# Start-up ordering between the first normalised tiles' stores and the neighbour gathers in a two-layer graph kernel

A Trainium2 kernel in raw Bass, reviewed for correctness before it was run.

## The reference

~~~python
import numpy as np
import jax
import jax.numpy as jnp
def _softmax(x, axis=-1):
    return jax.nn.softmax(x, axis=axis)
def _gelu(x):
    return jax.nn.gelu(x, approximate=True)
def _silu(x):
    return jax.nn.silu(x)
def _sigmoid(x):
    return jax.nn.sigmoid(x)
def _layernorm(x, axis=-1, eps=1e-5):
    m = jnp.mean(x, axis=axis, keepdims=True)
    v = jnp.var(x, axis=axis, keepdims=True)
    return (x - m) / jnp.sqrt(v + eps)
def _scatter_add(tgt, idx, src, axis=0):
    return tgt.at[idx].add(src)
def _segment_sum(src, seg, n):
    return jax.ops.segment_sum(src, seg, n)
kernel_name = 'mk_adj_preln_d2_adj_256_de66d6'
def setup_inputs(seed: int = 0):
    np.random.seed(seed)
    _w = jnp.asarray
    def _rec_inputs():
        import jax
        import jax.numpy as jnp
        _gk = jax.random.key(seed)
        x = -0.0005146 + 1 * jax.random.normal(jax.random.fold_in(_gk, 1), (8, 2048, 256), jnp.float32)
        _w = (1.0 + jnp.arange(2048, dtype=jnp.float32)) ** -0.5
        _w = _w / _w.mean()
        _pij = jnp.clip(0.015625 * _w[:, None] * _w[None, :], 0.0, 1.0)
        _a = jax.random.uniform(jax.random.fold_in(_gk, 2), (8, 2048, 2048)) < _pij
        adj = _a.astype(jnp.int32)
        return x, adj
    x, adj = _rec_inputs()
    def _L0_gnn_setup():
        import jax, jax.numpy as jnp
        import numpy as np
        B, N, C, OUT, S = (4, 2048, 256, 256, 25)
        DENSITY = 0.008
        key = jax.random.key(seed)
        kA, kX, kW = jax.random.split(key, 3)
        A = jax.random.bernoulli(kA, DENSITY, (B, N, N)).astype(jnp.int32)
        X = jax.random.normal(kX, (B, N, C), dtype=jnp.float32)
        W = jax.random.normal(kW, (2 * C, OUT), dtype=jnp.float32) * np.float32(1.0 / np.sqrt(2 * C))
        b = jnp.zeros((OUT,), dtype=jnp.float32)
        return {'A': A, 'X': X, 'W': W, 'b': b}
    _L0_gnn_all = _L0_gnn_setup()
    _L0_gnn_in = {k: v for k, v in _L0_gnn_all.items() if k in ('W', 'b', )}
    del _L0_gnn_all
    def _L1_gnn_setup():
        import jax, jax.numpy as jnp
        import numpy as np
        NEG_BIG = -9000000000000000.0
        ALPHA = 0.2
        key = jax.random.key(seed)
        k1, k2, k3, k4 = jax.random.split(key, 4)
        B, N, Fin, Fout = (8, 2048, 256, 256)
        h = jax.random.normal(k1, (B, N, Fin), dtype=jnp.float32)
        adj = jax.random.randint(k2, (B, N, N), 0, 2, dtype=jnp.int32)
        limW = 1.414 * np.sqrt(6.0 / (Fin + Fout))
        W = jax.random.uniform(k3, (Fin, Fout), jnp.float32, -limW, limW)
        lima = 1.414 * np.sqrt(6.0 / (2 * Fout + 1))
        a = jax.random.uniform(k4, (2 * Fout, 1), jnp.float32, -lima, lima)
        return {'h': h, 'adj': adj, 'W': W, 'a': a}
    _L1_gnn_all = _L1_gnn_setup()
    _L1_gnn_in = {k: v for k, v in _L1_gnn_all.items() if k in ('W', 'a', )}
    del _L1_gnn_all
    return {
        "x": x,
        "adj": adj,
        "L0_gnn_W": _L0_gnn_in["W"],
        "L0_gnn_b": _L0_gnn_in["b"],
        "L1_gnn_W": _L1_gnn_in["W"],
        "L1_gnn_a": _L1_gnn_in["a"],
    }
def reference(x, adj, L0_gnn_W, L0_gnn_b, L1_gnn_W, L1_gnn_a):
    import jax
    import jax.numpy as jnp
    def _L0_gnn_ref(A, X, W, b):
        import jax, jax.numpy as jnp
        import numpy as np
        B, N, C, OUT, S = (4, 2048, 256, 256, 25)
        DENSITY = 0.008
        mask = A != 0
        neg_inf = jnp.float32(-jnp.inf)
        pri = -jnp.arange(N, dtype=jnp.float32)
        scores = jnp.where(mask, pri, neg_inf)
        vals, idx = jax.lax.top_k(scores, S)
        valid = vals > neg_inf
        feats = jax.vmap(lambda x, i: x[i])(X, idx)
        feats = jnp.where(valid[..., None], feats, neg_inf)
        agg = feats.max(axis=2)
        degree = mask.sum(axis=-1)
        agg = jnp.where((degree <= S)[..., None], jnp.maximum(agg, 0.0), agg)
        h = jnp.concatenate([X, agg], axis=-1)
        out = jax.nn.relu(jnp.einsum('bnf,fo->bno', h, W) + b)
        return out
    def _L1_gnn_ref(h, adj, W, a):
        import jax, jax.numpy as jnp
        import numpy as np
        NEG_BIG = -9000000000000000.0
        ALPHA = 0.2
        Fout = W.shape[1]
        wh = jnp.einsum('bni,io->bno', h, W)
        a1 = a[:Fout, 0]
        a2 = a[Fout:, 0]
        s1 = wh @ a1
        s2 = wh @ a2
        e = jax.nn.leaky_relu(s1[:, :, None] + s2[:, None, :], negative_slope=ALPHA)
        e = jnp.where(adj > 0, e, NEG_BIG)
        attention = jax.nn.softmax(e, axis=2)
        h_prime = jnp.einsum('bmn,bno->bmo', attention, wh)
        return h_prime
    h = jnp.maximum(_layernorm(x, axis=-1), 0.0)
    x = x + _L0_gnn_ref(adj, h, L0_gnn_W, L0_gnn_b)
    h = jnp.maximum(_layernorm(x, axis=-1), 0.0)
    x = x + _L1_gnn_ref(h, adj, L1_gnn_W, L1_gnn_a)
    return x
_drawn_inputs = setup_inputs
def setup_inputs(seed=0):
    import zlib
    import numpy as np
    out = dict(_drawn_inputs(seed))
    spreads = {'L0_gnn_b': (0.0, 0.1)}
    factors = {}
    for name, (base, spread) in spreads.items():
        noise = np.random.default_rng([zlib.crc32(name.encode()), seed]).standard_normal(out[name].shape)
        drawn = base * np.exp(spread * noise) if base else spread * noise
        out[name] = jnp.asarray(drawn.astype(out[name].dtype))
    for name, factor in factors.items():
        out[name] = (out[name] * factor).astype(out[name].dtype)
    return out
~~~

## The kernel before

This version failed with a data race:

~~~text
RaceCondition: Single-core race (core 0)
WRITE(rows) without proper synchronization with prior op READ(rows) that updates h_stored1 to 144, but this WRITE only waited on h_stored1 >= 128. Both are SDMA packets (numbered per (queue, engine) ring, over the whole run, in the order their producers registered them): prior is packets on HWDGE queue of Activation (qActDynamicHW) engines 0,1,2,3,4,5,6,7,8,9,10,11,12,13,14,15 (#17 on engine 0); current is packets on SWDGE queue 0 (qPoolDynamic) engines 0,1,2,3,4,5,6,7,8,9,10,11,12,13,14,15 (#42 on engine 0): different DMA queues, and nothing but a waited semaphore orders packets across queues [cut]
Prior Instruction I-3414 : ACT DMACopy wait:S[h_made]>=18 out=[dt.float32@table_set+557312:[[256, 128], [1, 256]]] in=[dt.float32@rows_set+10752:[[12800, 128], [1, 256]]] queue=qActDynamicHW mode=Copy oob_is_err=True cce_op=AluOpType.bypass single_packet=False ant_dge_precooked=True  update:S[h_stored1]+=16
Current Instruction I-757 :  PL DMACopy out=[dt.float32@rows_set+10752:[[12800, 128], [1, 256]]] in=[dt.float32@table_set:[[256, 6147], [1, 256]], dt.uint32@picks_set+42:[[50, 128], [1, 1]], R[Pool_last_index_755]] queue=qPoolDynamic mode=Copy oob_is_err=True cce_op=AluOpType.bypass single_packet=False ant_dge_precooked=False  update:S[rows_loaded1]+=16
~~~

~~~python
from contextlib import ExitStack
import concourse.bass as bass
from concourse import mybir
P = 128
GRAPHS, NODES, CH = 8, 2048, 256
PICKS = 25
TILES_PER_GRAPH = NODES // P
TILES = GRAPHS * TILES_PER_GRAPH
TABLE_ROWS = NODES + 1
TABLE_GRAPHS = 3
ZERO_RUN = (TABLE_GRAPHS - 1) * TABLE_ROWS * CH // P
ROUNDS = (PICKS + 7) // 8
GROUP = 8
GROUPS = NODES // GROUP
TOP = 8 * ROUNDS
NORM_LEAD, UPDATE_LAG, ATTEND_LAG, RESULT_LAG = 18, 2, 18, 19
LN_EPS = 1e-5
NEWTON_STEPS = 3
ROOT_GUESS = 0x5F3759DF
LEAKY_SLOPE = 0.2
NEG_BIG = -9e15
CHUNKS = NODES // 512
PHASES = [
    (0, 2, "np", "np"),
    (2, 4, "npu", "npu"),
    (4, 18, "npu", "npu"),
    (18, 20, "npua", "npuar"),
    (20, 110, "npuar", "npuar"),
    (110, 128, "puar", "puar"),
    (128, 130, "uar", "uar"),
    (130, 146, "ar", "ar"),
    (146, 148, "r", ""),
]
def run_steps(eng, body):
    for first, end, even, odd in PHASES:
        if end - first == 2:
            body(first, 0, even)
            body(first + 1, 1, odd)
            continue
        with eng.Fori(0, (end - first) // 2) as pair:
            body(pair * 2 + first, 0, even)
            body(pair * 2 + (first + 1), 1, odd)
def wait(eng, sem, count):
    if not isinstance(count, int) or count > 0:
        eng.wait_ge(sem, count)
def hold(eng, sem, count):
    eng.wait_ge(sem, count)
    eng.nop(nofuse=True)
def in_slot(tile, slot):
    return (tile - slot) // 2 + 1
def graph_layers(nc, x, adj, w0, b0, w1, a1, out):
    fp32, bf16 = mybir.dt.float32, mybir.dt.bfloat16
    i32, u32 = mybir.dt.int32, mybir.dt.uint32
    ALU = mybir.AluOpType
    ACT = mybir.ActivationFunctionType
    AX = mybir.AxisListType
    x_rows = x.rearrange("g n c -> (g n) c")
    adj_rows = adj.rearrange("g n m -> (g n) m")
    out_rows = out.rearrange("g n c -> (g n) c")
    table = nc.dram_tensor("table", [TABLE_GRAPHS * TABLE_ROWS, CH], fp32, kind="Internal").ap()
    x1_rows = nc.dram_tensor("x1_rows", [GRAPHS * NODES, CH], fp32, kind="Internal").ap()
    def tile_rows(rows, tile):
        return rows[bass.ds(tile * P, P), :]
    def table_tile(tile):
        graph_slot = tile // TILES_PER_GRAPH % TABLE_GRAPHS
        return table[bass.ds(graph_slot * TABLE_ROWS + tile % TILES_PER_GRAPH * P, P), :]
    with ExitStack() as ctx:
        def sb(name, shape, dt=fp32):
            return ctx.enter_context(nc.sbuf_tensor(name, shape, dt))
        def ps(name, shape, dt=fp32):
            return ctx.enter_context(nc.psum_tensor(name, shape, dt))
        def sem(name):
            return ctx.enter_context(nc.semaphore(name))
        def sem2(name):
            return [sem(f"{name}{i}") for i in range(2)]
        ident = sb("ident", [P, P])
        ident_b = sb("ident_b", [P, P], bf16)
        ones = sb("ones", [P, P])
        byte_w = sb("byte_w", [P, P // GROUP], bf16)
        group_base = sb("group_base", [P, GROUPS])
        group_bits = sb("group_bits", [P, TOP, GROUP], i32)
        group_off = sb("group_off", [P, TOP, GROUP], i32)
        table_base = sb("table_base", [P, 9])
        w0_sb = sb("w0_sb", [P, 4, CH])
        b0_sb = sb("b0_sb", [1, CH])
        w1s = sb("w1s", [P, 2, CH + 1])
        wa = sb("wa", [P, 4])
        w2_bc = sb("w2_bc", [P, 2, P])
        ln_stats = sb("ln_stats", [P, NORM_LEAD, 6])
        ln_mv = sb("ln_mv", [P, NORM_LEAD, 2])
        ln_var = sb("ln_var", [P, NORM_LEAD])
        ln_root = sb("ln_root", [P, NORM_LEAD])
        ln_err = sb("ln_err", [P, NORM_LEAD])
        ln_scale = sb("ln_scale", [P, 2, 2])
        ln_shift = sb("ln_shift", [P, 2, 2])
        first_scale = sb("first_scale", [P, NORM_LEAD])
        first_shift = sb("first_shift", [P, NORM_LEAD])
        x_norm = sb("x_norm", [P, 2, CH])
        h_out = sb("h_out", [P, 2, CH])
        adj_pick = sb("adj_pick", [P, NODES], i32)
        is_nbr = sb("is_nbr", [P, NODES], bf16)
        is_nbr_t = sb("is_nbr_t", [P, TILES_PER_GRAPH, P], bf16)
        group_val = sb("group_val", [P, 2, GROUPS])
        top_val = sb("top_val", [P, TOP])
        top_int = sb("top_int", [P, TOP], i32)
        top_col = sb("top_col", [P, TOP], i32)
        nbr_bits = sb("nbr_bits", [P, TOP, GROUP], i32)
        col_keys = sb("col_keys", [P, TOP, GROUP])
        keys = sb("keys", [P, 2, TOP * GROUP])
        top_keys = sb("top_keys", [P, TOP])
        picks = sb("picks", [P, 2, PICKS], u32)
        rows = sb("rows", [P, 2, PICKS * CH])
        x_upd = sb("x_upd", [P, 2, CH])
        h_upd = sb("h_upd", [P, 2, CH])
        agg = sb("agg", [P, CH])
        ha_t = sb("ha_t", [P, 4, P])
        x1 = sb("x1", [P, 2, CH])
        h2 = sb("h2", [P, CH])
        h2_t = sb("h2_t", [P, 2, P])
        wh = sb("wh", [P, 2 * TILES_PER_GRAPH, CH + 1])
        s1 = sb("s1", [P, 2 * TILES_PER_GRAPH])
        s2 = sb("s2", [P, 2 * NODES])
        adj_att = sb("adj_att", [P, NODES], i32)
        off_mask = sb("off_mask", [P, NODES], bf16)
        s2_cur = sb("s2_cur", [P, NODES])
        row_max = sb("row_max", [P, 1])
        s1_cur = sb("s1_cur", [P, 2])
        e = sb("e", [P, 2, NODES])
        neg_pre = sb("neg_pre", [P, 1])
        neg_max = sb("neg_max", [P, 2])
        prob_t = sb("prob_t", [P, CHUNKS, 4, P])
        inv_sum = sb("inv_sum", [P, 1])
        x1_att = sb("x1_att", [P, 2, CH])
        result = sb("result", [P, 2, CH])
        zeros = wh[:].rearrange("p t c -> p (t c)")[:, 0:ZERO_RUN]
        first_x = rows[:, 0, 0:NORM_LEAD * CH].rearrange("p (t c) -> p t c", c=CH)
        first_h = rows[:, 1, 0:NORM_LEAD * CH].rearrange("p (t c) -> p t c", c=CH)
        a_bc, a_prod = e[:, 0, 0:2 * CH], e[:, 0, 2 * CH:3 * CH]
        ident_zero = e[:, 1, 0:P]
        group_base_i = adj_pick[:, 0:GROUPS]
        table_base_i = adj_pick[:, GROUPS:GROUPS + 9]
        update_ps = ps("update_ps", [P, 512])
        y_ps, wh_ps, s2_ps = update_ps[:, 0:CH], update_ps[:, 0:CH + 1], update_ps[:, CH + 128:CH + 256]
        nbr_ps = [ps(f"nbr_ps{i}", [P, 8, P], bf16) for i in range(2)]
        byte_ps = ps("byte_ps", [P, 512])
        pt_ps = [ps(f"pt_ps{i}", [P, 4, P]) for i in range(2)]
        att_ps = ps("att_ps", [P, 512])
        weights_loaded, x_first_loaded = sem("weights_loaded"), [sem(f"x_first_loaded{i}") for i in range(3)]
        pool_made, dve_consts_made, wa_made = sem("pool_made"), sem("dve_consts_made"), sem("wa_made")
        ident_made, first_shift_made = sem("ident_made"), sem("first_shift_made")
        zeros_made, zero_stored = sem("zeros_made"), sem("zero_stored")
        x_norm_loaded, adj_pick_loaded, x_upd_loaded = sem2("x_norm_loaded"), sem("adj_pick_loaded"), sem2("x_upd_loaded")
        h_upd_loaded, adj_att_loaded, x1_att_loaded = sem2("h_upd_loaded"), sem("adj_att_loaded"), sem2("x1_att_loaded")
        rows_loaded = sem2("rows_loaded")
        h_stored, x1_stored, result_stored = sem2("h_stored"), sem2("x1_stored"), sem2("result_stored")
        dve_done = sem("dve_done")
        ln_shift_made, h_made = sem("ln_shift_made"), sem("h_made")
        nbr_made, nbr_ps_made, nbr_t_made, byte_made = sem("nbr_made"), sem("nbr_ps_made"), sem("nbr_t_made"), sem("byte_made")
        vals_made, picks_made = sem("vals_made"), sem("picks_made")
        agg_made, ha_ps_made, ha_t_made, y_made = sem("agg_made"), sem("ha_ps_made"), sem("ha_t_made"), sem("y_made")
        x1_made, h2_made, h2_ps_made, h2_t_made = sem("x1_made"), sem("h2_made"), sem("h2_ps_made"), sem("h2_t_made")
        wh_ps_made, s2_made = sem("wh_ps_made"), sem("s2_made")
        s2_cur_made, mask_made, masked_made = sem("s2_cur_made"), sem("mask_made"), sem("masked_made")
        pre_made, neg_max_made, prob_made = sem("pre_made"), sem("neg_max_made"), sem("prob_made")
        pt_ps_made, pt_made, att_made = sem("pt_ps_made"), sem("pt_made"), sem("att_made")
        result_made = sem("result_made")
        block = ctx.enter_context(nc.Block())
        @block.sync
        def _(sp):
            third = NORM_LEAD // 3
            for i, loaded in enumerate(x_first_loaded):
                sp.dma_start(first_x[:, i * third:(i + 1) * third, :],
                             x_rows[i * third * P:(i + 1) * third * P, :].rearrange("(t p) c -> p t c", p=P)
                             ).then_inc(loaded, 16)
            sp.dma_start(w1s[:, :, 0:CH], w1.rearrange("(k p) o -> p k o", p=P)).then_inc(weights_loaded, 16)
            sp.dma_start(a_bc, a1.rearrange("n a -> a n").broadcast_to([P, 2 * CH])).then_inc(weights_loaded, 16)
            sp.dma_start(w0_sb[:], w0.rearrange("(k p) o -> p k o", p=P)).then_inc(weights_loaded, 16)
            sp.dma_start(b0_sb[:], b0.rearrange("(a n) -> a n", a=1)).then_inc(weights_loaded, 16)
            sp.wait_ge(zeros_made, 1)
            sp.dma_start(table[NODES:TABLE_ROWS, :], zeros[0:1, 0:CH]).then_inc(zero_stored, 16)
            others = table[TABLE_ROWS:TABLE_GRAPHS * TABLE_ROWS, :].rearrange("r c -> (r c)")
            sp.dma_start(others.rearrange("(p f) -> p f", p=P), zeros).then_inc(zero_stored, 16)
            def step(k, slot, stages):
                nrm, upd, att = k + NORM_LEAD, k - UPDATE_LAG, k - ATTEND_LAG
                if "p" in stages:
                    if isinstance(k, int) and k == 0:
                        sp.wait_ge(dve_consts_made, 2)
                    wait(sp, nbr_made, k)
                    sp.dma_start(adj_pick[:], tile_rows(adj_rows, k)).then_inc(adj_pick_loaded, 16)
                if "a" in stages:
                    wait(sp, mask_made, att)
                    sp.dma_start(adj_att[:], tile_rows(adj_rows, att)).then_inc(adj_att_loaded, 16)
                if "u" in stages:
                    wait(sp, x1_made, upd - 1)
                    sp.dma_start(x_upd[:, slot, :], tile_rows(x_rows, upd)).then_inc(x_upd_loaded[slot], 16)
                    wait(sp, ha_ps_made, upd - 1)
                    wait(sp, h_stored[slot], in_slot(upd, slot) * 16)
                    sp.dma_start(h_upd[:, slot, :], table_tile(upd)).then_inc(h_upd_loaded[slot], 16)
                if "a" in stages:
                    wait(sp, result_made, att - 1)
                    wait(sp, x1_stored[slot], in_slot(att, slot) * 16)
                    sp.dma_start(x1_att[:, slot, :], tile_rows(x1_rows, att)).then_inc(x1_att_loaded[slot], 16)
                if "n" in stages:
                    wait(sp, h_made, nrm - 1)
                    sp.dma_start(x_norm[:, slot, :], tile_rows(x_rows, nrm)).then_inc(x_norm_loaded[slot], 16)
            run_steps(sp, step)
            for stored in (*h_stored, *x1_stored, *result_stored):
                sp.wait_ge(stored, TILES // 2 * 16)
            sp.wait_ge(zero_stored, 32)
        @block.gpsimd
        def _(pool):
            pool.memset(ident_zero, 0.0).then_inc(pool_made, 1)
            pool.memset(ones[:], 1.0).then_inc(pool_made, 1)
            pool.memset(byte_w[:], 0.0).then_inc(pool_made, 1)
            pool.iota(group_base_i, [[-GROUPS, GROUPS]], base=GROUPS * GROUPS, channel_multiplier=0).then_inc(pool_made, 1)
            pool.iota(table_base_i, [[0, 3], [TABLE_ROWS, TABLE_GRAPHS]], base=NODES,
                      channel_multiplier=0).then_inc(pool_made, 1)
            pool.iota(group_off[:], [[0, TOP], [1, GROUP]], base=0, channel_multiplier=0).then_inc(pool_made, 1)
            for o in range(GROUP):
                pool.memset(group_bits[:, :, o:o + 1], 1 << (GROUP - 1 - o)).then_inc(pool_made, 1)
            pool.wait_ge(pool_made, 14)
            pool.affine_select(out=ident[:], in_=ident_zero, compare_op=ALU.not_equal, fill=1.0, base=0,
                               pattern=[[-1, P]], channel_multiplier=1).then_inc(pool_made, 1)
            for o in range(GROUP):
                pool.affine_select(out=byte_w[:], in_=byte_w[:], compare_op=ALU.not_equal,
                                   fill=float(1 << (GROUP - 1 - o)), base=-o,
                                   pattern=[[-GROUP, P // GROUP]], channel_multiplier=1).then_inc(pool_made, 1)
                pool.wait_ge(pool_made, 16 + o)
            pool.wait_ge(zero_stored, 32)
            def step(k, slot, stages):
                if "p" in stages:
                    graph = k // TILES_PER_GRAPH
                    for stored in h_stored:
                        pool.wait_ge(stored, (graph + 1) * (TILES_PER_GRAPH // 2 * 16))
                    wait(pool, agg_made, k - 1)
                    hold(pool, picks_made, k + 1)
                    for i in range(PICKS):
                        pool.indirect_dma_start(
                            out=rows[:, slot, i * CH:(i + 1) * CH], out_offset=None, in_=table,
                            in_offset=bass.IndirectOffsetOnAxis(ap=picks[:, slot, i:i + 1], axis=0),
                        ).then_inc(rows_loaded[slot], 16)
            run_steps(pool, step)
        @block.vector
        def _(dve):
            done = [0]
            def own(instruction):
                instruction.then_inc(dve_done, 1)
                done[0] += 1
                dve.wait_ge(dve_done, done[0])
            def restart():
                dve.sem_clear(dve_done)
                done[0] = 0
            def largest(top, values):
                for n in range(ROUNDS):
                    eight = top[:, 8 * n:8 * n + 8]
                    own(dve.max(eight, values[:, n % 2, :]))
                    if n < ROUNDS - 1:
                        own(dve.match_replace(values[:, 1 - n % 2, :], eight, values[:, n % 2, :], 0.0))
            def norm_scale(scale, columns):
                var, root, err = ln_var[:, columns], ln_root[:, columns], ln_err[:, columns]
                own(dve.tensor_scalar(var, ln_mv[:, columns, 1], LN_EPS, None, ALU.add))
                own(dve.tensor_scalar(root.bitcast(i32), var.bitcast(i32), -0.5, float(ROOT_GUESS), ALU.mult, ALU.add))
                for i in range(NEWTON_STEPS):
                    own(dve.tensor_tensor(err, root, root, ALU.mult))
                    own(dve.scalar_tensor_tensor(err, err, -0.5, var, ALU.mult, ALU.mult))
                    own(dve.scalar_tensor_tensor(scale if i == NEWTON_STEPS - 1 else root, err, 1.5, root,
                                                 ALU.add, ALU.mult))
            dve.memset(zeros, 0.0).then_inc(zeros_made, 1)
            for tile in range(NORM_LEAD):
                if tile % (NORM_LEAD // 3) == 0:
                    dve.wait_ge(x_first_loaded[tile // (NORM_LEAD // 3)], 16)
                last = dve.bn_stats(ln_stats[:, tile, :], first_x[:, tile, :])
            own(last)
            for tile in range(NORM_LEAD):
                last = dve.bn_aggr(ln_mv[:, tile, :], ln_stats[:, tile, :])
            own(last)
            norm_scale(first_scale[:], slice(0, NORM_LEAD))
            dve.scalar_tensor_tensor(first_shift[:], ln_mv[:, :, 0], -1.0, first_scale[:], ALU.mult,
                                     ALU.mult).then_inc(first_shift_made, 1)
            dve.wait_ge(pool_made, 23)
            dve.tensor_copy(group_base[:], group_base_i).then_inc(dve_consts_made, 1)
            dve.tensor_copy(table_base[:], table_base_i).then_inc(dve_consts_made, 1)
            dve.tensor_copy(ident_b[:], ident[:]).then_inc(dve_consts_made, 1)
            dve.wait_ge(weights_loaded, 64)
            for half in range(2):
                for k in range(2):
                    n = 2 * half + k
                    own(dve.tensor_tensor(a_prod, w1s[:, k, 0:CH], a_bc[:, half * CH:(half + 1) * CH], ALU.mult))
                    own(dve.tensor_reduce(out=wa[:, n:n + 1], in_=a_prod, axis=AX.X, op=ALU.add))
            for k in range(2):
                dve.tensor_copy(w1s[:, k, CH:CH + 1], wa[:, k:k + 1]).then_inc(dve_consts_made, 1)
                dve.tensor_scalar(w2_bc[:, k, :], ones[:], wa[:, 2 + k:3 + k], None,
                                  ALU.mult).then_inc(dve_consts_made, 1)
            dve.wait_ge(zero_stored, 32)
            dve.memset(wh[:, :, CH:CH + 1], 1.0).then_inc(dve_consts_made, 1)
            dve.wait_ge(dve_consts_made, 8)
            def step(k, slot, stages):
                nrm, upd, att, res = k + NORM_LEAD, k - UPDATE_LAG, k - ATTEND_LAG, k - RESULT_LAG
                restart()
                if "p" in stages:
                    wait(dve, nbr_ps_made, k * 2)
                    dve.wait_ge(adj_pick_loaded, (k + 1) * 16)
                    dve.tensor_scalar(is_nbr[:], adj_pick[:], 0, None, ALU.not_equal).then_inc(nbr_made, 1)
                if "a" in stages:
                    dve.wait_ge(adj_att_loaded, (att + 1) * 16)
                    dve.tensor_scalar(off_mask[:], adj_att[:], 0, NEG_BIG, ALU.is_le,
                                      ALU.mult).then_inc(mask_made, 1)
                    dve.wait_ge(mask_made, att + 1)
                    wait(dve, pt_ps_made, (att - 1) * CHUNKS)
                    hold(dve, s2_cur_made, att + 1)
                    dve.tensor_tensor_reduce(out=e[:, slot, :], in0=s2_cur[:], in1=off_mask[:], scale=1.0,
                                             scalar=-3.0e38, op0=ALU.add, op1=ALU.max,
                                             accum_out=row_max[:]).then_inc(masked_made, 1)
                if "u" in stages:
                    dve.wait_ge(rows_loaded[slot], in_slot(upd, slot) * (PICKS * 16))
                    wait(dve, ha_ps_made, upd)
                    dve.tensor_reduce(out=agg[:], in_=rows[:, slot, :].rearrange("p (k c) -> p c k", c=CH),
                                      axis=AX.X, op=ALU.max).then_inc(agg_made, 1)
                if "r" in stages:
                    dve.wait_ge(att_made, res + 1)
                    own(dve.reciprocal(inv_sum[:], att_ps[:, CH:CH + 1]))
                    dve.wait_ge(x1_att_loaded[1 - slot], in_slot(res, 1 - slot) * 16)
                    wait(dve, result_stored[1 - slot], (in_slot(res, 1 - slot) - 1) * 16)
                    dve.scalar_tensor_tensor(result[:, 1 - slot, :], att_ps[:, 0:CH], inv_sum[:],
                                             x1_att[:, 1 - slot, :], ALU.mult, ALU.add).then_inc(result_made, 1)
                if "a" in stages:
                    dve.wait_ge(masked_made, att + 1)
                    dve.wait_ge(pre_made, att + 1)
                    own(dve.tensor_scalar(neg_pre[:], row_max[:], s1_cur[:, slot:slot + 1], -1.0, ALU.add, ALU.mult))
                    dve.scalar_tensor_tensor(e[:, slot, :], e[:, slot, :], LEAKY_SLOPE, e[:, slot, :], ALU.mult, ALU.max)
                    wait(dve, prob_made, att - 1)
                    dve.scalar_tensor_tensor(neg_max[:, slot:slot + 1], neg_pre[:], LEAKY_SLOPE, neg_pre[:], ALU.mult,
                                             ALU.min).then_inc(neg_max_made, 1)
                if "p" in stages:
                    dve.wait_ge(byte_made, k + 1)
                    own(dve.scalar_tensor_tensor(group_val[:, 1, :], byte_ps[:, 0:GROUPS], 0.0, group_base[:],
                                                 ALU.is_gt, ALU.mult))
                    dve.tensor_tensor(group_val[:, 0, :], group_val[:, 1, :], byte_ps[:, 0:GROUPS],
                                      ALU.add).then_inc(vals_made, 1)
                    hold(dve, vals_made, k + 1)
                    largest(top_val, group_val)
                if "u" in stages:
                    dve.wait_ge(y_made, upd + 1)
                    dve.wait_ge(x_upd_loaded[slot], in_slot(upd, slot) * 16)
                    wait(dve, x1_stored[slot], (in_slot(upd, slot) - 1) * 16)
                    dve.scalar_tensor_tensor(x1[:, slot, :], y_ps, 0.0, x_upd[:, slot, :], ALU.max,
                                             ALU.add).then_inc(x1_made, 1)
                if "n" in stages or "u" in stages:
                    if "n" in stages:
                        dve.wait_ge(x_norm_loaded[slot], in_slot(nrm - NORM_LEAD, slot) * 16)
                        last = dve.bn_stats(ln_stats[:, 0, :], x_norm[:, slot, :])
                    if "u" in stages:
                        dve.wait_ge(x1_made, upd + 1)
                        last = dve.bn_stats(ln_stats[:, 1, :], x1[:, slot, :])
                    own(last)
                    if "n" in stages:
                        last = dve.bn_aggr(ln_mv[:, 0, :], ln_stats[:, 0, :])
                    if "u" in stages:
                        last = dve.bn_aggr(ln_mv[:, 1, :], ln_stats[:, 1, :])
                    own(last)
                    if "n" in stages:
                        wait(dve, h_made, nrm - 1)
                    if "u" in stages:
                        wait(dve, h2_made, upd - 1)
                    c = slice(0 if "n" in stages else 1, 2 if "u" in stages else 1)
                    norm_scale(ln_scale[:, slot, c], c)
                    dve.scalar_tensor_tensor(ln_shift[:, slot, c], ln_mv[:, c, 0], -1.0, ln_scale[:, slot, c],
                                             ALU.mult, ALU.mult).then_inc(ln_shift_made, 1)
                if "p" in stages:
                    wide = [P, TOP, GROUP]
                    own(dve.tensor_copy(top_int[:], top_val[:]))
                    own(dve.tensor_scalar(top_col[:], top_int[:], 8, 3, ALU.logical_shift_right,
                                          ALU.logical_shift_left))
                    own(dve.tensor_tensor(nbr_bits[:], top_int[:].unsqueeze(2).broadcast_to(wide), group_bits[:],
                                          ALU.bitwise_and))
                    own(dve.tensor_tensor(col_keys[:], top_col[:].unsqueeze(2).broadcast_to(wide), group_off[:],
                                          ALU.subtract))
                    own(dve.scalar_tensor_tensor(keys[:, 0, :], nbr_bits[:].rearrange("p t o -> p (t o)"), 0,
                                                 col_keys[:].rearrange("p t o -> p (t o)"), ALU.not_equal, ALU.mult))
                    largest(top_keys, keys)
                    dve.tensor_scalar(picks[:, slot, :], top_keys[:, 0:PICKS], -1.0,
                                      table_base[:, bass.ds(k // TILES_PER_GRAPH, 1)], ALU.mult,
                                      ALU.add).then_inc(picks_made, 1)
            run_steps(dve, step)
        @block.scalar
        def _(act):
            act.wait_ge(first_shift_made, 1)
            for tile in range(NORM_LEAD):
                act.activation(first_h[:, tile, :], first_x[:, tile, :], ACT.Relu, bias=first_shift[:, tile:tile + 1],
                               scale=first_scale[:, tile:tile + 1]).then_inc(h_made, 1)
                if tile == TILES_PER_GRAPH:
                    act.wait_ge(zero_stored, 32)
                    for stored in h_stored:
                        act.wait_ge(stored, TILES_PER_GRAPH // 2 * 16)
                act.wait_ge(h_made, tile + 1)
                act.dma_start(table_tile(tile), first_h[:, tile, :]).then_inc(h_stored[tile % 2], 16)
            def step(k, slot, stages):
                nrm, upd, att, res = k + NORM_LEAD, k - UPDATE_LAG, k - ATTEND_LAG, k - RESULT_LAG
                if "p" in stages:
                    for half in range(2):
                        act.wait_ge(nbr_ps_made, k * 2 + half + 1)
                        if half == 0:
                            wait(act, byte_made, k)
                        act.activation(is_nbr_t[:, 8 * half:8 * half + 8, :], nbr_ps[half][:],
                                       ACT.Copy).then_inc(nbr_t_made, 1)
                if "a" in stages:
                    graph = att // TILES_PER_GRAPH
                    act.wait_ge(s2_made, (graph + 1) * TILES_PER_GRAPH)
                    wait(act, neg_max_made, att - 1)
                    act.activation(s1_cur[:, slot:slot + 1], s1[:, bass.ds(att % (2 * TILES_PER_GRAPH), 1)], ACT.Copy)
                    wait(act, masked_made, att)
                    act.activation(s2_cur[:], s2[:, bass.ds(graph % 2 * NODES, NODES)],
                                   ACT.Copy).then_inc(s2_cur_made, 1)
                    act.wait_ge(s2_cur_made, att + 1)
                    act.wait_ge(masked_made, att + 1)
                    act.activation(e[:, slot, :], e[:, slot, :], ACT.Identity,
                                   bias=s1_cur[:, slot:slot + 1]).then_inc(pre_made, 1)
                if "u" in stages:
                    act.wait_ge(ha_ps_made, upd + 1)
                    wait(act, y_made, upd)
                    act.activation(ha_t[:].rearrange("p j n -> p (j n)"), update_ps[:], ACT.Copy).then_inc(ha_t_made, 1)
                if "r" in stages:
                    act.wait_ge(result_made, res + 1)
                    act.dma_start(tile_rows(out_rows, res), result[:, 1 - slot, :]).then_inc(result_stored[1 - slot], 16)
                if "a" in stages:
                    act.wait_ge(neg_max_made, att + 1)
                    act.activation(e[:, slot, :], e[:, slot, :], ACT.Exp,
                                   bias=neg_max[:, slot:slot + 1]).then_inc(prob_made, 1)
                    for q in range(CHUNKS):
                        act.wait_ge(pt_ps_made, att * CHUNKS + q + 1)
                        if q == 0:
                            wait(act, att_made, att)
                        act.activation(prob_t[:, q, :, :], pt_ps[q % 2][:], ACT.Copy).then_inc(pt_made, 1)
                if "u" in stages:
                    act.wait_ge(ln_shift_made, k + 1)
                    wait(act, h2_ps_made, upd)
                    act.activation(h2[:], x1[:, slot, :], ACT.Relu, bias=ln_shift[:, slot, 1:2],
                                   scale=ln_scale[:, slot, 1:2]).then_inc(h2_made, 1)
                    act.dma_start(tile_rows(x1_rows, upd), x1[:, slot, :]).then_inc(x1_stored[slot], 16)
                    act.wait_ge(h2_ps_made, upd + 1)
                    wait(act, wh_ps_made, upd)
                    act.activation(h2_t[:].rearrange("p j n -> p (j n)"), update_ps[:, 0:2 * P],
                                   ACT.Copy).then_inc(h2_t_made, 1)
                if "n" in stages:
                    act.wait_ge(ln_shift_made, k + 1)
                    wait(act, h_stored[slot], (in_slot(nrm, slot) - 1) * 16)
                    act.activation(h_out[:, slot, :], x_norm[:, slot, :], ACT.Relu, bias=ln_shift[:, slot, 0:1],
                                   scale=ln_scale[:, slot, 0:1]).then_inc(h_made, 1)
                    act.wait_ge(h_made, nrm + 1)
                    act.dma_start(table_tile(nrm), h_out[:, slot, :]).then_inc(h_stored[slot], 16)
                if "u" in stages:
                    place = upd % (2 * TILES_PER_GRAPH)
                    act.wait_ge(wh_ps_made, upd + 1)
                    act.activation(wh[:, bass.ds(place, 1), 0:CH], wh_ps[:, 0:CH], ACT.Copy)
                    act.activation(s1[:, bass.ds(place, 1)], wh_ps[:, CH:CH + 1], ACT.Copy)
                    act.activation(s2[:, bass.ds(place * P, P)], s2_ps, ACT.Copy).then_inc(s2_made, 1)
            run_steps(act, step)
        @block.tensor
        def _(pe):
            pe.wait_ge(pool_made, 23)
            pe.wait_ge(weights_loaded, 64)
            pe.wait_ge(dve_consts_made, 8)
            def step(k, slot, stages):
                upd, att = k - UPDATE_LAG, k - ATTEND_LAG
                if "p" in stages:
                    pe.wait_ge(nbr_made, k + 1)
                    for half in range(2):
                        wait(pe, nbr_t_made, (k - 1) * 2 + half + 1)
                        for j in range(8):
                            col = (8 * half + j) * P
                            last = pe.transpose(nbr_ps[half][:, j, :], is_nbr[:, col:col + P], ident_b[:])
                        last.then_inc(nbr_ps_made, 1)
                    wait(pe, vals_made, k)
                    pe.wait_ge(nbr_t_made, k * 2 + 2)
                    width = P // GROUP
                    for j in range(TILES_PER_GRAPH):
                        last = pe.matmul(byte_ps[:, j * width:(j + 1) * width], is_nbr_t[:, j, :], byte_w[:],
                                         start=True, stop=True)
                    last.then_inc(byte_made, 1)
                if "u" in stages:
                    wait(pe, s2_made, upd)
                    pe.wait_ge(h_upd_loaded[slot], in_slot(upd, slot) * 16)
                    pe.wait_ge(agg_made, upd + 1)
                    for j in range(4):
                        half = (h_upd[:, slot, :] if j < 2 else agg[:])[:, j % 2 * P:(j % 2 + 1) * P]
                        last = pe.transpose(update_ps[:, j * P:(j + 1) * P], half, ident[:])
                    last.then_inc(ha_ps_made, 1)
                    pe.wait_ge(ha_t_made, upd + 1)
                    for j in range(4):
                        pe.matmul(y_ps, ha_t[:, j, :], w0_sb[:, j, :], start=j == 0, stop=False)
                    pe.matmul(y_ps, ones[0:1, :], b0_sb[:], start=False, stop=True).then_inc(y_made, 1)
                def transpose_chunk(q):
                    chunk = att * CHUNKS + q
                    wait(pe, pt_made, chunk - 1)
                    for j in range(4):
                        col = (4 * q + j) * P
                        last = pe.transpose(pt_ps[q % 2][:, j, :], e[:, slot, col:col + P], ident[:])
                    last.then_inc(pt_ps_made, 1)
                def multiply_chunk(q):
                    pe.wait_ge(pt_made, att * CHUNKS + q + 1)
                    for j in range(4):
                        node_tile = 4 * q + j
                        place = att // TILES_PER_GRAPH % 2 * TILES_PER_GRAPH + node_tile
                        last = pe.matmul(att_ps[:, 0:CH + 1], prob_t[:, q, j, :], wh[:, bass.ds(place, 1), :],
                                         start=node_tile == 0, stop=node_tile == TILES_PER_GRAPH - 1)
                    if q == CHUNKS - 1:
                        last.then_inc(att_made, 1)
                if "a" in stages:
                    pe.wait_ge(prob_made, att + 1)
                    transpose_chunk(0)
                    wait(pe, result_made, att)
                    pe.wait_ge(s2_made, (att // TILES_PER_GRAPH + 1) * TILES_PER_GRAPH)
                    for q in range(1, CHUNKS):
                        transpose_chunk(q)
                        multiply_chunk(q - 1)
                    multiply_chunk(CHUNKS - 1)
                if "u" in stages:
                    pe.wait_ge(h2_made, upd + 1)
                    for j in range(2):
                        last = pe.transpose(update_ps[:, j * P:(j + 1) * P], h2[:, j * P:(j + 1) * P], ident[:])
                    last.then_inc(h2_ps_made, 1)
                    pe.wait_ge(h2_t_made, upd + 1)
                    for j in range(2):
                        pe.matmul(wh_ps, h2_t[:, j, :], w1s[:, j, :], start=j == 0, stop=j == 1)
                    for j in range(2):
                        last = pe.matmul(s2_ps, w2_bc[:, j, :], h2_t[:, j, :], start=j == 0, stop=j == 1)
                    last.then_inc(wh_ps_made, 1)
            run_steps(pe, step)
_INS = ["x", "adj", "L0_gnn_W", "L0_gnn_b", "L1_gnn_W", "L1_gnn_a"]
def kernel(**inputs):
    import numpy as np
    import concourse.bacc as bacc
    from concourse.bass_utils import run_bass_kernel_spmd
    nc = bacc.Bacc("TRN2", target_bir_lowering=False, num_devices=1)
    arrays, args = {}, []
    for name in _INS:
        array = np.ascontiguousarray(inputs[name])
        arrays[name] = array
        args.append(nc.dram_tensor(name, array.shape, mybir.dt.from_np(array.dtype), kind="ExternalInput").ap())
    out = nc.dram_tensor("out", (GRAPHS, NODES, CH), mybir.dt.float32, kind="ExternalOutput").ap()
    graph_layers(nc, *args, out)
    ran = run_bass_kernel_spmd(nc, [arrays], core_ids=[0])
    return ran.results[0]["out"]
~~~

## The change

The first 18 normalised tiles are staged in `first_h`, which borrows slot 1 of the gather buffer `rows`, and are stored from there to the DRAM `table`. The change makes the Pool engine wait, before its first gather into slot 1 (tile 1), until all 18 stores have finished reading that staging area. Both `h_stored` semaphores must reach `NORM_LEAD // 2 * 16`. Later steps keep the per-graph wait alone, since `first_h` is never used again.

~~~diff
--- before.py
+++ after.py
@@ -231,8 +231,11 @@
                 if "p" in stages:
                     graph = k // TILES_PER_GRAPH
                     for stored in h_stored:
                         pool.wait_ge(stored, (graph + 1) * (TILES_PER_GRAPH // 2 * 16))
+                    if isinstance(k, int) and k == 1:
+                        for stored in h_stored:
+                            pool.wait_ge(stored, NORM_LEAD // 2 * 16)
                     wait(pool, agg_made, k - 1)
                     hold(pool, picks_made, k + 1)
                     for i in range(PICKS):
                         pool.indirect_dma_start(
~~~

## The check

The check is the build for the chip, then a run in the instruction-level simulator with its race detector on. The run must end, and the outputs must be finite and agree with the reference within bounds. The ways it can end:

A. it passes
B. a data race: two accesses to the same memory (SBUF, PSUM or DRAM) that nothing orders, a PSUM bank conflict among them
C. a semaphore race: a wait that different increments can meet, or an increment or clear that is not ordered with a wait and can change what the wait sees
D. deadlock or hang: instructions wait on each other for ever, whether the build finds the cycle, the simulator stops, or the run times out
E. NaN or inf turns up in an output or on the way
F. wrong values: finite, but they differ from the reference by more than the check allows
G. a read of memory that was never written or still holds another tile's data, or an access out of bounds
H. the build refuses the kernel: no space, an operand or instruction that the hardware rules do not allow, or a check of the builder such as low-precision accumulation
I. the chip stops the program with an error

## The review, before the run

**The reported race.** `rows_set+10752` is 6400 + 17·256, so it is tile 17 of `first_h` and column block i=17 of slot 1. Tile 17 is the ninth odd store and takes `h_stored1` to 144. Pool had waited only for `(graph + 1) * (TILES_PER_GRAPH // 2 * 16)` = 128. The new wait is 9·16 = 144 on both semaphores.
- The first phase `(0, 2, ...)` is unrolled, so k is the integer 1 and the branch is emitted.
- Tile 16 (`h_stored0` = 144) was already ordered. ACT waits for it in step 0's "n" stage, before the step 1 copies that lead to `byte_made` and `picks_made`.
- Blocks 18..24 of slot 1 do not overlap `first_h`.

**Is the count exact?** The Trainium skill's "DMA: Bandwidth & Descriptors" warns that in-flight DMAs sharing a semaphore can satisfy a wait early.
- Tiles 16 and 17 are issued only after both semaphores reach 128.
- Tiles 18 and 19 wait for `(in_slot(nrm, slot) - 1) * 16` = 144, so 144 means nine finished stores.
- SP's wait for 16 at upd=0 comes after `nbr_made` >= 2. That implies DVE step 0, its `byte_made` wait, and hence ACT's prelude wait for 128.

**Deadlock from the new wait.** All 18 stores are issued in ACT's prelude and none depends on a gather. Safe.

**Slot 0 over `first_x`.** `picks_made` >= 1 follows ACT step 0, which follows the prelude's `act.wait_ge(h_made, tile + 1)` up to 18. Safe.

**Gather loop.** `wait(pool, agg_made, k - 1)` covers the reader of tile k-2. `rows_loaded` is waited at 400 per tile, with one tile in flight per slot, and ends at 25600. DVE rewrites `picks[slot]` only after waiting for tile k-2's rows in the same step.

**`table` reuse.** Graph g+3 starts writing at k = 16g+30. Graph g's last gather was waited for by DVE at 16g+17, and the last `h_upd` load was consumed in that same step. Both reach ACT through `ln_shift_made` and `ha_ps_made`. The zero rows are never overwritten.

**`update_ps`, the most shared bank.** Each hand-over is waited:
- transposes after `s2_made`
- y after `ha_t_made`
- h2 transposes after `h2_made`, which follows the y read
- wh and s2 after `h2_t_made`

**Other PSUM.** `att_ps` is guarded by `result_made`, `byte_ps` by `vals_made`, `pt_ps` by `pt_made` at chunk-1, and `nbr_ps` by `nbr_t_made`. These are seven separate banks with no two open accumulation groups in one.

**`x1` slot.** The store is waited through `x1_stored`. The h2 read of upd-2 is covered because PE waited for `h2_made` in the previous step, before `y_made`.

**`e`, `neg_max`, `s1_cur`, `s2_cur`.** Reuse is held by `pt_ps_made` at `(att - 1) * CHUNKS`, `prob_made`, `neg_max_made` and `masked_made`. The in-place leaky step precedes `neg_max_made` on the same queue.

**`wh`, `s1`, `s2`.** There are 32 places. upd=32 overwrites place 0 at k=34. PE's att=15 matmuls belong to step 33 and precede `wh_ps_made` 33.

**Phase ends.** "n" ends at k=109 (tile 127), "p" at 127, "u" at 129, "a" at 145 and "r" at 146. `ln_shift_made` reaches 130, and the six store semaphores reach 1024, as SP expects. No loop has a negative wait.

**Numerics.** Keys are at most 65791 and exact in fp32. A missing neighbour has key 0 and maps to `NODES` + offset, the zero row, which is right because h >= 0. A masked score underflows to 0 after Exp, and an all-masked row gives uniform weights. Three Newton steps suffice.

**Least trust.** The earlier run stopped at k=1, so the attention stages and the register-valued waits and slices from k=4 on have not been exercised. An ordering gap there is the main remaining risk, but none appears on paper.

A 0.81, B 0.07, C 0.02, D 0.03, E 0.01, F 0.03, G 0.01, H 0.01, I 0.01

Forecast: A

## The result

The version passed the check.

## Why

**The place that failed.** The report names `rows_set+10752`. That is 6400 + 17·256, so it is column block i=17 of slot 1. `first_h` also lies in slot 1, and there it is tile 17. The gather's index operand, `picks_set+42`, agrees: 25 + 17 in `picks`, again slot 1, i=17. Ring numbers #17 and #42, counted from zero, fit the eighteenth store and the eighteenth gather of the second tile (25 + 17), so this is the gather of k=1.

**What was missing.** Tile 17 is the ninth odd tile, so its store takes `h_stored1` to 9·16 = 144. Pool's only wait on that semaphore up to k=1 was `(graph + 1) * (TILES_PER_GRAPH // 2 * 16)` = 128. ACT itself waits for 144 on that semaphore in the "n" stage of step 1. DVE makes the picks of step 1 without waiting for that stage, so the wait did not reach Pool.

**What orders it now.** `pool.wait_ge(stored, NORM_LEAD // 2 * 16)` waits for 144 on both semaphores before the 25 gathers of k=1. The two runs differ only in this wait: without it the race was reported, and with it the check passes.

**Why 144 means the right stores.** Tiles 16 and 17 are issued only after ACT waits for `TILES_PER_GRAPH // 2 * 16` = 128 on both semaphores. The tenth store on each semaphore, tile 18 or 19, first waits for `(in_slot(nrm, slot) - 1) * 16` = 144. A tenth store therefore cannot supply part of the count.

**Why one trip is enough.** Pool runs in order, so its later slot-1 gathers come after this wait. `first_h` is written and read only in ACT's prelude.

**Why the branch is emitted.** The phase `(0, 2, "np", "np")` takes the `end - first == 2` path, so k is the Python integer 1. If those steps shared a `Fori` with the steps after them, k would no longer be an integer. `isinstance(k, int)` would then drop the wait (not run).

**Why it does not hang.** All 18 stores sit in ACT's prelude and need no gather. Waiting for `NORM_LEAD * 16` = 288 would be different: `h_stored1` reaches 288 with tile 35, stored at k=17. DVE stops at step 3 on `rows_loaded[1]`, which the k=1 gathers must raise, so ACT would never reach tile 35 (not run).

**The neighbours.**
- Slot 0 over `first_x`: the first picks follow the copies of ACT's step 0, and ACT's prelude has by then waited for `h_made` up to 18.
- Tile 16 in slot 1: ACT waits for `h_stored0` = 144 in step 0, ahead of the step 1 copies that lead to the second `picks_made`. The semaphore-0 half of the new wait is therefore a second cover.
- Gather slot reuse: `wait(pool, agg_made, k - 1)` covers the reader two tiles back.
- Table reuse: graph g+3 is first stored at k = 16g+30, while graph g's last rows are consumed at 16g+17.
- `update_ps`: each hand-over has its own wait, among them `s2_made`, `ha_t_made`, `h2_made` and `h2_t_made`.
- Numerics: keys stay at or below 65791, and a missing neighbour's key of 0 selects the zero row.

**What is not settled.** No run leaves out any of these other waits, so the pass does not show which of them is needed. No margin on the numerical bounds is printed.

## On a chip

The pass shows that the detector accepted the simulated run, with results within bounds; no run on a chip is shown. The new ordering rests on completion semaphores reaching their full counts, which the skill page on DMA gives as the sign that data has landed. The timing and the accuracy of the ScalarE functions on silicon rest on nothing shown.

## The review in hindsight

The forecast was right. The step that decided it was turning `rows_set+10752` into tile 17 and block 17, then checking that the new count of 144 is the ninth store on each semaphore. It went on to show that tiles 18 and 19 cannot be issued earlier, which closes the case of a full count made up by a later store. It also closed the deadlock question by noting that no prelude store depends on a gather.

There is one small gap. The review argues the trip k=1 but never states why later slot-1 gathers need no wait of their own. The answer is Pool's program order, together with the fact that `first_h` is neither read nor written after the prelude. Its doubt about the unexercised attention stages was fair on the evidence then available, and the pass removes it for the simulated run.

## What to carry to other kernels

When a buffer lends its space to start-up data, count the last start-up reader's increment and compare it with the wait of the first engine that overwrites the space. A wait sized for another purpose, such as one graph's 16 tiles, can fall one store short, on each of two semaphores, of an 18-tile prelude. After raising a count, check that the next increment on that semaphore is itself held until the count is reached. Check too that nothing feeding the count depends on the waiter.
